# Earlier row gathers on the Pool queue, a fourth tile transposed by TensorE, and weight square sums folded on ScalarE

A Trainium2 kernel in raw Bass, reviewed for correctness before it was run.

## The reference

~~~python
import numpy as np
import jax
import jax.numpy as jnp
def _softmax(x, axis=-1):
    return jax.nn.softmax(x, axis=axis)
def _gelu(x):
    return jax.nn.gelu(x, approximate=True)
def _silu(x):
    return jax.nn.silu(x)
def _sigmoid(x):
    return jax.nn.sigmoid(x)
def _layernorm(x, axis=-1, eps=1e-05):
    m = jnp.mean(x, axis=axis, keepdims=True)
    v = jnp.var(x, axis=axis, keepdims=True)
    return (x - m) / jnp.sqrt(v + eps)
def _scatter_add(tgt, idx, src, axis=0):
    return tgt.at[idx].add(src)
def _segment_sum(src, seg, n):
    return jax.ops.segment_sum(src, seg, n)
kernel_name = 'mk_cond_resid_d1_seqx_r4_8c6c49'
def setup_inputs(seed: int=0):
    np.random.seed(seed)
    _w = jnp.asarray
    def _rec_inputs():
        import jax
        import jax.numpy as jnp
        _rk = jax.random.key(seed)
        x = -0.0002928 + 1 * jax.random.normal(jax.random.fold_in(_rk, 1), (64, 64, 256), jnp.float32)
        _lenS = 64 - jax.random.randint(jax.random.fold_in(_rk, 7), (64,), 0, max(1, 64 // 4) + 1, jnp.int32)
        _lenS2 = 64 - jax.random.randint(jax.random.fold_in(_rk, 8), (64,), 0, max(1, 64 // 4) + 1, jnp.int32)
        cond_256 = -0.106481 + 1.03144 * jax.random.normal(jax.random.fold_in(_rk, 11), (64, 64), jnp.float32)
        return (x, cond_256)
    x, cond_256 = _rec_inputs()
    def _L0_cond_setup():
        import jax, jax.numpy as jnp
        import numpy as np
        TOP_K = 2
        EPS = 1e-06
        B, S, H, G, E, M = (2, 512, 256, 64, 8, 512)
        key = jax.random.key(seed)
        ks = jax.random.split(key, 16)
        s_h = 1.0 / np.sqrt(H)
        s_g = 1.0 / np.sqrt(G)
        s_m = 1.0 / np.sqrt(M)
        return {'x': jax.random.normal(ks[0], (B, S, H), jnp.float32), 'genre_embed': jax.random.normal(ks[1], (B, 1, G), jnp.float32), 'rms_w': jnp.ones((H,), jnp.float32), 'wg_W': jax.random.normal(ks[2], (H, E), jnp.float32) * s_h, 'wg_b': jnp.zeros((E,), jnp.float32), 'gg_W': jax.random.normal(ks[3], (G, E), jnp.float32) * s_g, 'gg_b': jnp.zeros((E,), jnp.float32), 'W1': jax.random.normal(ks[4], (E, H, M), jnp.float32) * s_h, 'b1': jnp.zeros((E, M), jnp.float32), 'W2': jax.random.normal(ks[5], (E, M, M), jnp.float32) * s_m, 'b2': jnp.zeros((E, M), jnp.float32), 'W3': jax.random.normal(ks[6], (E, M, H), jnp.float32) * s_m, 'b3': jnp.zeros((E, H), jnp.float32)}
    _L0_cond_all = _L0_cond_setup()
    _L0_cond_in = {k: v for k, v in _L0_cond_all.items() if k in ('rms_w', 'wg_W', 'wg_b', 'gg_W', 'gg_b', 'W1', 'b1', 'W2', 'b2', 'W3', 'b3')}
    del _L0_cond_all
    return {'x': x, 'cond_256': cond_256, 'L0_cond_rms_w': _L0_cond_in['rms_w'], 'L0_cond_wg_W': _L0_cond_in['wg_W'], 'L0_cond_wg_b': _L0_cond_in['wg_b'], 'L0_cond_gg_W': _L0_cond_in['gg_W'], 'L0_cond_gg_b': _L0_cond_in['gg_b'], 'L0_cond_W1': _L0_cond_in['W1'], 'L0_cond_b1': _L0_cond_in['b1'], 'L0_cond_W2': _L0_cond_in['W2'], 'L0_cond_b2': _L0_cond_in['b2'], 'L0_cond_W3': _L0_cond_in['W3'], 'L0_cond_b3': _L0_cond_in['b3']}
def reference(x, cond_256, L0_cond_rms_w, L0_cond_wg_W, L0_cond_wg_b, L0_cond_gg_W, L0_cond_gg_b, L0_cond_W1, L0_cond_b1, L0_cond_W2, L0_cond_b2, L0_cond_W3, L0_cond_b3):
    import jax
    import jax.numpy as jnp
    def _L0_cond_ref(x, genre_embed, rms_w, wg_W, wg_b, gg_W, gg_b, W1, b1, W2, b2, W3, b3):
        import jax, jax.numpy as jnp
        import numpy as np
        TOP_K = 2
        EPS = 1e-06
        E = W1.shape[0]
        var = jnp.mean(x * x, axis=-1, keepdims=True)
        xn = rms_w * (x * jax.lax.rsqrt(var + EPS))
        gate = xn @ wg_W + wg_b + (genre_embed @ gg_W + gg_b)
        gate_w = jax.nn.softmax(gate, axis=-1)
        topk_w, topk_i = jax.lax.top_k(gate_w, TOP_K)
        cw = jnp.sum(jax.nn.one_hot(topk_i, E, dtype=x.dtype) * topk_w[..., None], axis=-2)
        h1 = jax.nn.relu(jnp.einsum('bsh,ehm->bsem', x, W1) + b1)
        h2 = jax.nn.relu(jnp.einsum('bsem,emn->bsen', h1, W2) + b2)
        out_e = jnp.einsum('bsen,enh->bseh', h2, W3) + b3
        return jnp.einsum('bseh,bse->bsh', out_e, cw)
    x = x + _L0_cond_ref(x, cond_256[:, None, :], L0_cond_rms_w, L0_cond_wg_W, L0_cond_wg_b, L0_cond_gg_W, L0_cond_gg_b, L0_cond_W1, L0_cond_b1, L0_cond_W2, L0_cond_b2, L0_cond_W3, L0_cond_b3)
    return x
_drawn_inputs = setup_inputs
def setup_inputs(seed=0):
    import zlib
    import numpy as np
    out = dict(_drawn_inputs(seed))
    spreads = {'L0_cond_rms_w': (1.0, 0.2),
     'L0_cond_wg_b': (0.0, 0.1),
     'L0_cond_gg_b': (0.0, 0.1),
     'L0_cond_b1': (0.0, 0.32),
     'L0_cond_b2': (0.0, 0.1),
     'L0_cond_b3': (0.0, 0.1)}
    factors = {}
    for name, (base, spread) in spreads.items():
        noise = np.random.default_rng([zlib.crc32(name.encode()), seed]).standard_normal(out[name].shape)
        drawn = base * np.exp(spread * noise) if base else spread * noise
        out[name] = jnp.asarray(drawn.astype(out[name].dtype))
    for name, factor in factors.items():
        out[name] = (out[name] * factor).astype(out[name].dtype)
    return out
~~~

## The kernel before

This version passed the check below.

Parts that the change does not touch are left out, as marked.

~~~python
from contextlib import ExitStack
import concourse.bass as bass
from concourse import mybir
ALU = mybir.AluOpType
ACT = mybir.ActivationFunctionType
AX = mybir.AxisListType
RED = bass.bass_isa.ReduceOp
F32 = mybir.dt.float32
F16 = mybir.dt.float16
I32 = mybir.dt.int32
U32 = mybir.dt.uint32
P = 128
E = 8
H = 256
M = 512
N = 4096
J = N // P
G = 64
KH = H // P
KM = M // P
T = 256
SUB = T // P
MOST = (2 * N - E) // P + E
FULL = 2 * N // T
PAIRS = (MOST - 2 * FULL + 1) // 2
TILES = FULL + PAIRS
COLS = TILES * SUB
NAMES = FULL + 2 * PAIRS
ROW = H + E
RING = 3
BY_PE = 3
CHUNK = 2048
CHUNKS = 2 * E
WE = 2 * CHUNK
W1_AT, W3_AT, W2_AT = 0, KH * M, KH * M + KM * H
STAGES = 3
PRM = 12 + H
TOP_LOG = 15
EPS = 1e-6
FAR = 1 << 20
BATCH = 8
RUN = 4
RUNS = 2 * BATCH // RUN
HALF = CHUNK // 2
LEAST = (2 * N // P - E) // 2
FIRST = -(-LEAST // E)
PAIRED_AT = LEAST + 1
AFTER = PAIRED_AT + PAIRS - 1
LAST = TILES - 1
TILE_AT = [*range(LEAST), *range(FULL - 1, LAST), *range(LEAST, FULL - 1), LAST]
assert sorted(TILE_AT) == list(range(TILES))
OWN_EARLY = {PAIRED_AT - 5: (0, 0), PAIRED_AT - 4: (1, 0), PAIRED_AT - 3: (0, 1), PAIRED_AT - 2: (1, 1)}
FRONT = 2
PACE = 3
PLACES = 6
PLACE = [0 if q == CHUNKS - 1 else q % PLACES for q in range(CHUNKS)]
BEFORE = [max([p for p in range(q) if PLACE[p] == PLACE[q]], default=None) for q in range(CHUNKS)]
LOWS_AT, SQUARES_AT, SUMS_AT, HIGHS_AT, PARAMETERS_AT = {1: 2, 2: 3}, {}, {0: 1}, {0: 2, 1: 3}, {0: 1}
for rank in range(FRONT, E):
    begin = PACE * (rank - FRONT)
    SQUARES_AT.update({begin: 2 * rank, begin + 1: 2 * rank + 1})
    SUMS_AT[begin + 2] = rank
    HIGHS_AT.update({begin + 2: 2 * rank, begin + 3: 2 * rank + 1})
    LOWS_AT.update({begin + 3: 2 * rank, begin + 4: 2 * rank + 1})
    PARAMETERS_AT[begin + 3] = rank
    assert begin + 4 <= -(-LEAST * rank // E) - 2
assert max(LOWS_AT) < min(OWN_EARLY)
BATCHES = 2 * J // BATCH
SPAN = 2 * BATCH
LOWS_OF = {q: i for i, q in LOWS_AT.items()}
LOAD_AT = [None if BEFORE[q] is None or BEFORE[q] not in LOWS_OF else LOWS_OF[BEFORE[q]] + 1 for q in range(CHUNKS)]
ROWS_AT = {1: (BY_PE, BY_PE + 1), **{i: (i + RING,) for i in range(BY_PE - 1, TILES - RING)}}
assert sorted(n for at in ROWS_AT.values() for n in at) == list(range(BY_PE, TILES))
EARLY = 8
OUT_PARTS = 8
OUT_EARLY = 3
WARM_START = 24
WARM_TILES = 16
WARM_LAYER = 24
BIAS, MANT = 127, 23
XT = 4
POWERS = (0, J // 4, J // 2, 3 * J // 4, 7 * J // 8, J)
FLOOR = 1.5 * 2.0 ** 23 * T
FLOOR_P = 1.5 * 2.0 ** 23 * P
QUAD = 4
Q4 = J // 4
def build_moe(nc, x, small_in, cond_in, weights, b3, out):
    x_ext = nc.dram_tensor("x_ext", (N + 1, ROW), F32, kind="Internal").ap()
    with ExitStack() as ctx:
        def sb(name, shape, dt):
            return ctx.enter_context(nc.sbuf_tensor(name, shape, dt))
        def sem(name):
            return ctx.enter_context(nc.semaphore(name))
# ... lines 94 to 98 left out
        ident = sb("ident", [P, P], F32)
        tab_from = sb("tab_from", [P, COLS], I32)
        tab_to = sb("tab_to", [P, COLS], I32)
        etile = sb("etile", [P, NAMES], I32)
        order = sb("order", [P, E], I32)
        cfrom = sb("cfrom", [P, RING, SUB], I32)
        cto = sb("cto", [P, RING, SUB], I32)
        cw = sb("cw", [P, RING, SUB], F32)
# ... lines 107 to 197 left out
        peaks = w_lo[:, 5 * WE:5 * WE + 2 * P].bitcast(F32)
        def unread(first, n):
            return w_hi[:, first:first + n].bitcast(mybir.dt.bfloat16)
        def chunk_scale(q, a):
# ... lines 202 to 256 left out
        bank = [ctx.enter_context(nc.psum_tensor(f"bank{b}", [P, 512], F32)) for b in range(5)]
        y_banks = ctx.enter_context(nc.psum_tensor("y_banks", [P, SUB, 512], F32))
        bank += [y_banks[:, u, :] for u in range(SUB)]
        bank.append(ctx.enter_context(nc.psum_tensor("bank7", [P, 512], F32)))
# ... lines 261 to 287 left out
        s_order = sem("s_order")
        s_wsq = sem("s_wsq")
        s_sum = sem("s_sum")
        s_act = sem("s_act")
        s_whole = sem("s_whole")
# ... lines 293 to 309 left out
        s_m1 = sem("s_m1")
        s_dense = sem("s_dense")
        s_ext = sem("s_ext")
        s_sx = sem("s_sx")
        s_from = sem("s_from")
        s_tab = sem("s_tab")
        s_names = sem("s_names")
        s_pow = sem("s_pow")
        s_sums = sem("s_sums")
        s_rs = sem("s_rs")
        s_own = sem("s_own")
        s_idx = sem("s_idx")
        s_own1 = sem("s_own1")
        s_own2 = sem("s_own2")
        s_prm = sem("s_prm")
        s_cw = sem("s_cw")
        s_xg = [sem(f"s_xg{s}") for s in range(RING)]
        s_xp = sem("s_xp")
        s_xp0 = sem("s_xp0")
        s_xhi0 = sem("s_xhi0")
        s_xs0 = sem("s_xs0")
        s_xhi = sem("s_xhi")
        s_xs = sem("s_xs")
        s_xt = sem("s_xt")
        s_l1 = sem("s_l1")
# ... lines 335 to 337 left out
        s_l2 = sem("s_l2")
        s_h2f = sem("s_h2f")
        s_h2h = sem("s_h2h")
        s_h2 = sem("s_h2")
        s_l3 = sem("s_l3")
        s_y32 = sem("s_y32")
        s_y = sem("s_y")
        s_add = sem("s_add")
        def wait_lows(engine, q):
            engine.wait_ge(s_low, 2 * (q + 1))
        def wait_staged(engine, q):
            engine.wait_ge(s_w[PLACE[q]], 16 * PLACE[:q + 1].count(PLACE[q]))
        block = ctx.enter_context(nc.Block())
        @block.sync
        def _(sp):
            for c in range(Q4):
                js = J // Q4
                if c == 1:
                    sp.dma_start(packed[:, :], small_in).then_inc(s_small, 16)
                sp.dma_start(area[:, c * js * H:(c + 1) * js * H],
                             x.rearrange("(p j) h -> p (j h)", p=P)[:, c * js * H:(c + 1) * js * H])\
                  .then_inc(s_x[c], 16)
            for n in range(OUT_PARTS):
                first, size = n * N // OUT_PARTS, N // OUT_PARTS
                at_row = first + (1 if first >= N // 2 else 0)
                sp.dma_start(x_ext[at_row:at_row + size, 0:H], x[first:first + size, :]).then_inc(s_ext, 16)
            sp.dma_start(x_ext[N // 2:N // 2 + 1, 0:H], x[0:1, :]).then_inc(s_ext, 16)
            sp.dma_start(x_ext[N // 2:N // 2 + 1, H:ROW], x[0:1, 0:E]).then_inc(s_ext, 16)
            def copy_out(first, end):
                for n in range(first, end):
                    rows = slice(n * N // OUT_PARTS, (n + 1) * N // OUT_PARTS)
                    sp.dma_start(out[rows, :], x[rows, :]).then_inc(s_out0, 16)
# ... lines 370 to 391 left out
                load(q)
            sp.wait_ge(s_xg[1], SUB * 16)
            for q in range(2 * FRONT, PLACES):
                load(q)
            copy_out(OUT_EARLY, OUT_PARTS)
            for q in range(PLACES, CHUNKS):
                if LOAD_AT[q] is None:
                    load(q)
            for i in range(TILES):
                for q in range(PLACES, CHUNKS):
                    if LOAD_AT[q] == i:
                        load(q)
                for n in ROWS_AT.get(i, ()):
                    transpose_rows(n)
        @block.gpsimd
        def _(pool):
            chain = [0]
            def link(ins):
                chain[0] += 1
                ins.then_inc(s_pool, 1)
                pool.wait_ge(s_pool, chain[0])
            link(pool.memset(ident[:, :], 0.0))
            pool.affine_select(out=ident[:, :], in_=ident[:, :], compare_op=ALU.not_equal, fill=1.0,
                               base=0, pattern=[[-1, P]], channel_multiplier=1).then_inc(s_cid, 1)
            link(pool.memset(halves[:, :], -0.5))
            pool.memset(ones16[:, :], 1.0).then_inc(s_const, 1)
            link(pool.memset(ones32[:, :], 1.0))
            link(pool.memset(act_bias[:, 0:1], 1.5 * BIAS))
            link(pool.memset(act_bias[:, 1:2], TOP_LOG * 2.0 ** MANT))
# ... lines 421 to 423 left out
            pool.iota(rank[:, :], pattern=[[-1, E]], base=E, channel_multiplier=0,
                      allow_small_or_imprecise_dtypes=True).then_inc(s_const, 1)
            def power_of_two(to, exponent, square):
                link(pool.tensor_scalar(exponent, square.bitcast(I32), -0.5 * 2.0 ** -MANT, 1.5 * BIAS,
# ... lines 428 to 432 left out
            link(pool.iota(tokv[:, :], pattern=[[1, J]], base=-N // 2, channel_multiplier=J,
                           allow_small_or_imprecise_dtypes=True))
            link(pool.tensor_scalar(tokv[P // 2:P, :], tokv[P // 2:P, :], 1.0, None, ALU.add))
            pool.tensor_copy(values[:, 0:J], tokv[:, :])
            pool.tensor_copy(values[:, J:2 * J], tokv[:, :]).then_inc(s_const, 1)
            pool.iota(i_rank[:, :], pattern=[[1, E]], base=0, channel_multiplier=0,
                      allow_small_or_imprecise_dtypes=True).then_inc(s_const, 1)
            pool.iota(i_half[:, :], pattern=[[P, 2 * PAIRS + 1]], base=FULL * T - P, channel_multiplier=0,
                      allow_small_or_imprecise_dtypes=True).then_inc(s_const, 1)
            pool.iota(i_tile[:, 0:LEAST], pattern=[[T, LEAST]], base=0, channel_multiplier=0,
                      allow_small_or_imprecise_dtypes=True)
            pool.iota(i_tile[:, LEAST:PAIRED_AT], pattern=[[T, 1]], base=(FULL - 1) * T, channel_multiplier=0,
                      allow_small_or_imprecise_dtypes=True)
            pool.iota(i_tile[:, PAIRED_AT:PAIRED_AT + 2 * PAIRS], pattern=[[T, PAIRS], [0, 2]], base=FULL * T,
                      channel_multiplier=0, allow_small_or_imprecise_dtypes=True).then_inc(s_const, 1)
            pool.iota(i_tile[:, PAIRED_AT + 2 * PAIRS:], pattern=[[T, NAMES - PAIRED_AT - 2 * PAIRS]], base=LEAST * T,
                      channel_multiplier=0, allow_small_or_imprecise_dtypes=True).then_inc(s_const, 1)
            pool.iota(iota_one, pattern=[[-1, P]], base=0, channel_multiplier=0,
                      allow_small_or_imprecise_dtypes=True).then_inc(s_iota, 1)
            for first, end, base_at in ((0, LEAST, 0), (LEAST, AFTER, (FULL - 1) * T), (AFTER, LAST, LEAST * T),
                                        (LAST, TILES, LAST * T)):
# ... lines 454 to 512 left out
            def wait_free(i):
                pool.wait_ge(s_xp if i < BY_PE else s_xs, i + 1)
            def copy_columns(to, table, i, signal):
                pool.tensor_copy(to, table[:, bass.ds(i * SUB, SUB)]).then_inc(signal, 1)
            def gather(i, s, rows):
                for u in range(halves_of(i)):
                    pool.indirect_dma_start(
# ... lines 520 to 522 left out
            def copy_parameters(i, s):
# ... lines 524 to 533 left out
                return experts
            def copy_weights(i, s, experts):
                pool.wait_ge(s_xg[s], gathered(i) * 16)
                for u, e in enumerate(experts):
# ... lines 538 to 541 left out
            def add_rows(i, s):
                for u in range(halves_of(i)):
                    if paired(i) and u:
                        pool.wait_ge(s_add, (i * SUB + u) * 16)
                        pool.sem_inc(s_own, 1)
                    if by_halves(i):
                        pool.wait_ge(s_y, 2 * i + 2 + u)
                        pool.sem_inc(s_own, 1)
                    pool.indirect_dma_start(
                        out=out, out_offset=bass.IndirectOffsetOnAxis(ap=cto[:, s, u:u + 1].bitcast(U32), axis=0),
                        in_=yb[:, s, u, :], in_offset=None, bounds_check=N - 1, oob_is_err=False,
                        compute_op=ALU.add,
                    ).then_inc(s_add, 16)
            def gather_next(i, s):
                wait_free(i)
                copy_columns(cfrom[:, s, :], tab_from, i + RING, s_idx)
            def next_parameters(i, s):
                if i + RING == PAIRED_AT:
                    pool.wait_ge(s_wsq, 4 * E)
                if i + RING < TILES:
                    experts_of.append(copy_parameters(i + RING, s))
            def step(i, s, first=False, late=None, next2=True, next4=True):
                s1, s2 = (s + 1) % RING, (s + 2) % RING
                copy_columns(cto[:, s, :], tab_to, i, s_idx)
                if next4:
                    gather_next(i + 1, s1)
                    pool.wait_ge(s_idx, 2 * i + 3)
                    pool.sem_inc(s_own, 1)
                    gather(i + 1 + RING, s1, cfrom[:, s1, :])
                else:
                    looked = TILES - RING - 1
                    pool.wait_ge(s_idx, 2 * looked + (i - looked) + 2)
                if not by_halves(i):
                    pool.wait_ge(s_y, 2 * i + 3)
                    pool.sem_inc(s_own, 1)
                    next_parameters(i, s)
                if first:
                    pool.wait_ge(s_out0, OUT_PARTS * 16)
                else:
                    pool.wait_ge(s_add, i * SUB * 16)
                    pool.sem_inc(s_own, 1)
                add_rows(i, s)
                if by_halves(i):
                    next_parameters(i, s)
                if next2:
                    copy_weights(i + 2, s2, experts_of[i + 2])
                if late is not None:
                    link(parameters(late))
            pool.wait_ge(s_ext, (OUT_PARTS + 4) * 16)
            pool.wait_ge(s_from, 1)
            experts_of = []
            for i in range(RING):
                gather(i, i, tab_from[:, i * SUB:(i + 1) * SUB])
                if i == 0:
                    pool.wait_ge(s_whole, 1)
                    pool.wait_ge(s_order, 1)
                    link(parameters(0))
                    experts_of.append(copy_parameters(0, 0))
            for i in range(1, RING):
                experts_of.append(copy_parameters(i, i))
            for i in range(2):
                copy_weights(i, i, experts_of[i])
            gather_next(0, 0)
            pool.wait_ge(s_idx, 1)
            pool.sem_inc(s_own, 1)
            gather(RING, 0, cfrom[:, 0, :])
            pool.wait_ge(s_tab, 1)
            for i in range(TILES):
                step(i, i % RING, first=(i == 0), late=PARAMETERS_AT.get(i),
                     next2=i + 2 < TILES, next4=i + 1 + RING < TILES)
            pool.wait_ge(s_add, MOST * 16)
        @block.scalar
        def _(act):
            act.dma_start(cond_g[:, :], cond_in).then_inc(s_small, 16)
            for j in range(J):
                if j % 4 == 0:
                    act.wait_ge(s_x[j // 4], 16)
                act.activation(unread(j * H, H), x_sb[:, j, :], ACT.Square,
                               accum_out=ssq[:, j:j + 1]).then_inc(s_ssq, 1)
            chain = [0]
            def link(ins):
                chain[0] += 1
                ins.then_inc(s_act, 1)
                act.wait_ge(s_act, chain[0])
            def squares(q):
                wait_staged(act, q)
                for a in range(2):
                    n = 2 * q + a
                    if q < 2 * FRONT:
                        junk = unread(n * HALF, HALF)
                    else:
                        act.wait_ge(s_wsq, n)
                        junk = unread_late
                    act.activation(junk, staged(q)[:, a * HALF:(a + 1) * HALF], ACT.Square,
                                   accum_out=wsq[:, q // 2, 2 * (q % 2) + a:2 * (q % 2) + a + 1]).then_inc(s_wsq, 1)
            def weight_scales(e):
                act.wait_ge(s_sum, e + 1)
                if e == 0:
                    act.activation(whole, ps_whole, ACT.Copy).then_inc(s_whole, 1)
                act.activation(fsq[:, e, :], ps_sums, ACT.Copy)
                link(act.activation(expo[:, e, 0:3], ps_sums.bitcast(I32), ACT.Identity,
                                    scale=-0.5 * 2.0 ** -MANT, bias=act_bias[:, 0:1]))
                link(act.activation(scale[:, e, 0:3].bitcast(I32), expo[:, e, 0:3], ACT.Identity,
                                    scale=2.0 ** MANT, bias=act_bias[:, 1:2]))
                act.sem_inc(s_wsc, 1)
            def high_parts(q):
                for a in range(2):
# ... lines 649 to 661 left out
            for h in range(2):
                first = h * (N // 2 + 1)
                act.dma_start(x_ext[first:first + N // 2, H:ROW].rearrange("(p j) e -> p j e", j=J),
                              je(dense)[h * P // 2:(h + 1) * P // 2]).then_inc(s_ext, 16)
            squares(0)
# ... lines 667 to 669 left out
            high_parts(1)
            def x_high(i):
                if i == 0:
                    for k, came, signal in ((0, s_xp0, s_xhi0), (1, s_xp, s_xhi)):
# ... lines 674 to 676 left out
                    return
                if i < BY_PE:
                    act.wait_ge(s_xp, i + 1)
                    act.activation(xt(i)[:, 0, :], ps_x[:, :], ACT.Copy, scale=sx).then_inc(s_xhi, 1)
                    return
                act.wait_ge(s_xg[i % RING], gathered(i) * 16)
                if i > BY_PE:
                    act.wait_ge(s_xt, (i - BY_PE) * 16)
                act.activation(rows_of(i, 0), xg[:, i % RING, 0:halves_of(i), 0:H], ACT.Copy, scale=sx).then_inc(s_xhi, 1)
            def activate(i, slot, layer):
# ... lines 687 to 689 left out
                if two(i):
                    for u in range(SUB):
                        act.wait_ge(done, 2 * i + u + 1)
                        prm_u = parameters_of(i, slot, u)
                        for m in range(KM):
                            ins = act.activation(to[:, m * T + u * P:m * T + (u + 1) * P],
                                                 ps_h[layer][u][:, m * P:(m + 1) * P], ACT.Relu,
                                                 bias=prm_u[:, 4 + 4 * layer + m:5 + 4 * layer + m],
                                                 scale=prm_u[:, layer:layer + 1])
                            if m % 2:
                                ins.then_inc(signal, 1)
                    return
                for b in range(2):
                    act.wait_ge(done, 2 * i + b + 1)
                    parts, wide = (halves_of(i), P) if paired(i) else (1, T)
                    for a in range(2):
                        m = 2 * b + a
                        for u in range(parts):
                            prm_u = parameters_of(i, slot, u)
                            ins = act.activation(to[:, m * T + u * wide:m * T + (u + 1) * wide],
                                                 ps_h[layer][b][:, a * T + u * wide:a * T + (u + 1) * wide], ACT.Relu,
                                                 bias=prm_u[:, 4 + 4 * layer + m:5 + 4 * layer + m],
                                                 scale=prm_u[:, layer:layer + 1])
                        ins.then_inc(signal, 1)
            def weigh(i, slot):
                act.wait_ge(s_cw, i + 1)
                for u in range(halves_of(i)):
                    act.wait_ge(s_y32, pieces_before(i) + 2 + (u if by_halves(i) else 0))
                    act.activation(yb[:, slot, u, :], y32[:, u * H:(u + 1) * H], ACT.Copy,
                                   scale=cw[:, slot, u:u + 1]).then_inc(s_y, 1)
            def step(i, s, squared=None, high=None, next1=True):
                activate(i, s, 1)
                if next1:
                    activate(i + 1, (s + 1) % RING, 0)
                if i == 0:
                    x_high(2)
                for n in ROWS_AT.get(i, ()):
                    x_high(n)
                if high is not None:
                    if high % 2 == 0:
                        weight_scales(high // 2)
                    if high // 2 == E - 1:
                        wait_lows(act, 10)
                    high_parts(high)
                if squared is not None:
                    squares(squared)
                weigh(i, s)
            act.wait_ge(s_from, 1)
            act.wait_ge(s_sx, 1)
            act.sem_inc(s_y, 1)
            x_high(0)
            squares(2)
            activate(0, 0, 0)
            squares(3)
            x_high(1)
            for i in range(TILES):
                step(i, i % RING, squared=SQUARES_AT.get(i), high=HIGHS_AT.get(i), next1=i + 1 < TILES)
        @block.vector
        def _(dve):
            chain = [0]
# ... lines 750 to 908 left out
            def later_half_columns(r, between=None):
# ... lines 910 to 916 left out
                dve.tensor_tensor(hot_c[:, r], hot_c[:, r], values[:, span].rearrange("p (g n) -> p g n", n=RUN)
                                  .unsqueeze(2).to_broadcast(late), ALU.mult).then_inc(s_hotc, 1)
            def early_rows():
                dve.wait_ge(s_inv, BATCHES)
                dve.tensor_scalar(tab_from[:, 0:EARLY], ps_early, float(N // 2), None, ALU.add).then_inc(s_from, 1)
            for r in range(2 * J // SPAN):
                later_half_columns(r, between=early_rows if r == 0 else None)
            def tables():
# ... lines 925 to 933 left out
                dve.tensor_tensor(tab_to[:, :], code, pad, ALU.add).then_inc(s_tab, 1)
            def x_low(i):
                if i == 0:
                    for k, came, signal in ((0, s_xhi0, s_xs0), (1, s_xhi, s_xs)):
# ... lines 938 to 967 left out
            def finish_halves(i, slot):
                dve.wait_ge(s_y, 2 * i + 1)
                for u in range(halves_of(i)):
                    dve.wait_ge(s_l3, pieces_before(i) + 1 + u)
                    dve.scalar_tensor_tensor(y32[:, u * H:(u + 1) * H], ps_y[:, u, :], parameters_of(i, slot, u)[:, 2:3],
                                             parameters_of(i, slot, u)[:, 12:PRM], ALU.mult, ALU.add).then_inc(s_y32, 1)
            def copy_weights(i, u, layer):
                done, signal, first, wide = ((s_l1, s_own1, W1_AT, KH * M), (s_l2, s_own2, W2_AT, KM * M))[layer]
                if i > PAIRED_AT:
                    before = i - 1 if i < AFTER else AFTER - 1
                    dve.wait_ge(done, 2 * before + u + 1)
                name = dve.value_load(etile[0:1, name_at(i, u):name_at(i, u) + 1], min_val=0, max_val=E - 1)
                for part, w in zip(own_weights(u)[layer], (w_hi, w_lo)):
                    ins = dve.tensor_copy(part, w[:, bass.ds(name * WE + first, wide)])
                ins.then_inc(signal, 1)
            def step(i, s, late=None, next1=True, next2=True):
                split(i, 1)
                if next1 and two(i) and two(i + 1):
                    copy_weights(i + 1, 0, 1)
                if next1:
                    split(i + 1, 0)
                if next1 and two(i) and two(i + 1):
                    copy_weights(i + 1, 1, 1)
                if i == 0:
                    x_low(2)
                for n in ROWS_AT.get(i, ()):
                    x_low(n)
                if next2 and i + 2 > PAIRED_AT and two(i + 2):
                    for u in range(SUB):
                        copy_weights(i + 2, u, 0)
                if i in OWN_EARLY:
                    copy_weights(PAIRED_AT, *OWN_EARLY[i])
                if i in (AFTER, AFTER + 1):
                    copy_weights(LAST, 0, i - AFTER)
                if late is not None:
                    low_parts(late)
                if by_halves(i):
                    finish_halves(i, s)
                else:
                    finish(i, s)
            dve.wait_ge(s_sx, 1)
            dve.sem_inc(s_y32, 1)
            low_parts(0, (0,))
            x_low(0)
            low_parts(1)
            split(0, 0)
            low_parts(0, (1,))
            x_low(1)
            tables()
            experts_of_tiles()
            for i in range(TILES):
                step(i, i % RING, late=LOWS_AT.get(i),
                     next1=i + 1 < TILES, next2=i + 2 < TILES)
        @block.tensor
        def _(pe):
            def keep_busy(n, operand, unused):
                for _ in range(n):
                    nc.tensor.matmul(unused[:, 0:operand.shape[-1]], operand[:, 0:P], operand, start=True, stop=True)
            def transposes(jq):
                pe.wait_ge(s_x[jq], 16)
                for k in range(KH):
# ... lines 1029 to 1031 left out
                    for d in range(4):
                        ins = nc.tensor.transpose(bank[u % 4][:, d * P:(d + 1) * P],
                                                  x_sb[:, 4 * jq + d, k * P:(k + 1) * P], ident[:, :])
                    ins.then_inc(s_xtp, 1)
            def gates(jq):
                q = jq % QUAD
                for k in range(KH):
                    u = KH * jq + k
                    pe.wait_ge(s_xts, u + 1)
                    for d in range(4):
                        ins = nc.tensor.matmul(bank[4 + jq // QUAD][d * QUAD * E:(d + 1) * QUAD * E, 0:P], wgs[:, k, q, :],
                                               xT[:, u % XT, d * P:(d + 1) * P],
                                               start=(q == 0 and k == 0), stop=(q == QUAD - 1 and k == KH - 1),
                                               tile_position=(0, d * QUAD * E))
                    ins.then_inc(s_gmm, 1)
            def gates_back(h):
                pe.wait_ge(s_gts, h + 1)
                return nc.tensor.transpose(ps_gate[h], gates_t[:, h, :], ident[:, :])
            def weight_sums(e):
                pe.wait_ge(s_wsq, 4 * (e + 1))
                if e == 0:
                    pe.wait_ge(s_part, 1)
                    nc.tensor.matmul(ps_whole, ones32[:, :], part, start=True, stop=True)
                else:
                    pe.wait_ge(s_wsc, e)
                nc.tensor.matmul(ps_sums, ones32[:, :], wsq[:, e, 0:3], start=True, stop=False)
                nc.tensor.matmul(ps_sums[:, 2:3], ones32[:, :], wsq[:, e, 3:4], start=False, stop=True)\
                  .then_inc(s_sum, 1)
            pe.wait_ge(s_const, 1)
            keep_busy(WARM_START, ones16[:, :], bank[7])
            pe.wait_ge(s_cid, 1)
            transposes(0)
            for jq in range(1, Q4):
                transposes(jq)
                if jq == 1:
                    pe.wait_ge(s_wgs, 1)
                    nc.tensor.matmul(ps_genre, cond_s, ggw_s, start=True, stop=True).then_inc(s_genre, 1)
                gates(jq - 1)
                if jq == QUAD + 1:
                    gates_back(0)
            gates(Q4 - 1)
            gates_back(1).then_inc(s_gate, 1)
            pe.wait_ge(s_diag, 1)
            nc.tensor.matmul(ps_peaks, ones32[:, :], peaks, start=True, stop=True).then_inc(s_peaks, 1)
            pe.wait_ge(s_const, 7)
            pe.wait_ge(s_sel, 1)
            nc.tensor.matmul(ps_behind, behind[:, :], rowtot, start=True, stop=True)
            nc.tensor.matmul(ps_total, ones16[:, :], rowtot, start=True, stop=True).then_inc(s_cnt, 1)
            for b in range(BATCHES):
                pe.wait_ge(s_hot, b + 1)
                for n in range(BATCH):
                    column = b * BATCH + n
                    ins = nc.tensor.matmul(ps_early, hot_r[:, b, :, n],
                                           hot_e[:, column // RUN, :, column % RUN],
                                           start=(column == 0), stop=(column == 2 * J - 1))
                ins.then_inc(s_inv, 1)
            weight_sums(0)
            for r in range(2 * J // SPAN):
                pe.wait_ge(s_hotc, r + 1)
                for n in range(SPAN):
                    column = r * SPAN + n
                    ins = nc.tensor.matmul(ps_late, hot_r[:, column // BATCH, :, column % BATCH],
                                           hot_c[:, r, n // RUN, :, n % RUN],
                                           start=(column == 0), stop=(column == 2 * J - 1))
                ins.then_inc(s_late, 1)
            def transpose_x(i, slot, turn):
                pe.wait_ge(s_xg[slot], (turn * SUB - SUB + halves_of(i)) * 16)
                if i > 0:
                    pe.wait_ge(s_xs, i)
# ... lines 1101 to 1120 left out
            def halves_of_layer(own, chunks, parts, banks, signal, copied, ready):
                hi, lo = parts
                for u in range(SUB):
# ... lines 1124 to 1132 left out
                    ins.then_inc(signal, 1)
            def products(w, wide, own, first, chunks, parts, banks, m, ks):
                hi, lo = parts
                for k in ks:
# ... lines 1137 to 1182 left out
            def layer2(i, w):
# ... lines 1184 to 1197 left out
                pe.wait_ge(s_h1, 2 * i + 2)
                products(*tile, 0, late)
                products(*tile, 1, early + late).then_inc(s_l2, 1)
                if i == 0:
                    transpose_x(1, 1, 1)
                products(*tile, 2, late)
                products(*tile, 3, early + late).then_inc(s_l2, 1)
            def layer3_pair(i, w):
                pe.wait_ge(s_y32, pieces_before(i) + 1)
                for u in range(SUB):
                    pe.wait_ge(s_h2, 2 * i + 1 + u)
                    for k in range(KM):
                        cols = slice(k * T + u * P, k * T + (u + 1) * P)
                        for n, (hp, wp) in enumerate(((h2_hi, w_hi), (h2_hi, w_lo), (h2_lo, w_hi))):
                            ins = nc.tensor.matmul(
                                ps_y[:, u, :], hp[:, cols], wp[:, bass.ds(w[u % len(w)] + (W3_AT + k * H), H)],
                                start=(k == 0 and n == 0), stop=(k == KM - 1 and n == 2))
                    ins.then_inc(s_l3, 1)
            def layer3(i, w):
# ... lines 1217 to 1219 left out
                for part in range(2):
                    pe.wait_ge(s_h2, 2 * i + 1 + part)
                    for u in range(halves_of(i)):
                        for k in (2 * part, 2 * part + 1):
                            cols = slice(k * T + u * P, k * T + (u + 1) * P)
                            for n, (hp, wp) in enumerate(((h2_hi, w_hi), (h2_hi, w_lo), (h2_lo, w_hi))):
                                ins = nc.tensor.matmul(
                                    ps_y[:, u, :], hp[:, cols], wp[:, bass.ds(w[0] + (W3_AT + k * H), H)],
                                    start=(k == 0 and n == 0), stop=(k == KM - 1 and n == 2))
                        if part and (by_halves(i) or u == SUB - 1):
                            ins.then_inc(s_l3, 1)
            def step(i, s, turn, sums=None, next1=True):
                w = weights_at(i)
                layer2(i, w)
                if sums is not None:
                    weight_sums(sums)
                if next1:
                    layer1(i + 1, weights_at(i + 1))
                if two(i):
                    layer3_pair(i, w)
                else:
                    layer3(i, w)
                if i == 0:
                    transpose_x(i + 2, (s + 2) % RING, turn + (s + 2) // RING + 1)
            keep_busy(WARM_TILES, ones16[:, :], bank[2])
            pe.wait_ge(s_from, 1)
            transpose_x(0, 0, 1)
            keep_busy(WARM_LAYER, ones16[:, :], bank[2])
            layer1(0, weights_at(0))
            keep_busy(WARM_LAYER, ones16[:, :], bank[2])
            for i in range(TILES):
                step(i, i % RING, i // RING, sums=SUMS_AT.get(i), next1=i + 1 < TILES)
def kernel(x, cond_256, L0_cond_rms_w, L0_cond_wg_W, L0_cond_wg_b, L0_cond_gg_W, L0_cond_gg_b,
           L0_cond_W1, L0_cond_b1, L0_cond_W2, L0_cond_b2, L0_cond_W3, L0_cond_b3):
# ... lines 1254 to 1276 left out
    arrays = {name: np.ascontiguousarray(a) for name, a in arrays.items()}
    nc = bacc.Bacc("TRN2", target_bir_lowering=False, num_devices=1)
    args = [nc.dram_tensor(f"in_{name}", a.shape, F32, kind="ExternalInput").ap() for name, a in arrays.items()]
    out = nc.dram_tensor("out", (N, H), F32, kind="ExternalOutput").ap()
# ... lines 1281 to 1284 left out
~~~

## The change

The change takes the row gathers off the critical path. From the fourth trip on, Pool issues the gather for tile i+5 at trip i, copying the combine weights of tile i+2 out of the slot just before that slot is refilled. A fourth tile is transposed by TensorE, so the DMA-transpose pipeline starts on one regular schedule. ScalarE adds the two halves of the W2 square sums, so one matmul per expert is enough, and the block ends without a GpSimd drain.

~~~diff
--- before.py
+++ after.py
@@ -27,9 +27,9 @@
 COLS = TILES * SUB
 NAMES = FULL + 2 * PAIRS
 ROW = H + E
 RING = 3
-BY_PE = 3
+BY_PE = 4
 CHUNK = 2048
 CHUNKS = 2 * E
 WE = 2 * CHUNK
 W1_AT, W3_AT, W2_AT = 0, KH * M, KH * M + KM * H
@@ -41,8 +41,9 @@
 BATCH = 8
 RUN = 4
 RUNS = 2 * BATCH // RUN
 HALF = CHUNK // 2
+SUMS = 5
 LEAST = (2 * N // P - E) // 2
 FIRST = -(-LEAST // E)
 PAIRED_AT = LEAST + 1
 AFTER = PAIRED_AT + PAIRS - 1
@@ -68,10 +69,11 @@
 BATCHES = 2 * J // BATCH
 SPAN = 2 * BATCH
 LOWS_OF = {q: i for i, q in LOWS_AT.items()}
 LOAD_AT = [None if BEFORE[q] is None or BEFORE[q] not in LOWS_OF else LOWS_OF[BEFORE[q]] + 1 for q in range(CHUNKS)]
-ROWS_AT = {1: (BY_PE, BY_PE + 1), **{i: (i + RING,) for i in range(BY_PE - 1, TILES - RING)}}
-assert sorted(n for at in ROWS_AT.values() for n in at) == list(range(BY_PE, TILES))
+ROWS_AT = {i: i + RING for i in range(BY_PE - RING, TILES - RING)}
+GATHERS_AT = {0: (RING + 1,), 1: (RING + 2,), 2: (RING + 3, RING + 4), **{i: (i + RING + 2,) for i in range(3, TILES - RING - 2)}}
+assert [n for at in GATHERS_AT.values() for n in at] == list(range(RING + 1, TILES))
 EARLY = 8
 OUT_PARTS = 8
 OUT_EARLY = 3
 WARM_START = 24
@@ -318,8 +320,9 @@
         s_sums = sem("s_sums")
         s_rs = sem("s_rs")
         s_own = sem("s_own")
         s_idx = sem("s_idx")
+        s_cfrom = sem("s_cfrom")
         s_own1 = sem("s_own1")
         s_own2 = sem("s_own2")
         s_prm = sem("s_prm")
         s_cw = sem("s_cw")
@@ -346,9 +349,9 @@
         def wait_lows(engine, q):
             engine.wait_ge(s_low, 2 * (q + 1))
         def wait_staged(engine, q):
             engine.wait_ge(s_w[PLACE[q]], 16 * PLACE[:q + 1].count(PLACE[q]))
-        block = ctx.enter_context(nc.Block())
+        block = ctx.enter_context(nc.Block(no_gpsimd_drain=True))
         @block.sync
         def _(sp):
             for c in range(Q4):
                 js = J // Q4
@@ -400,10 +403,10 @@
             for i in range(TILES):
                 for q in range(PLACES, CHUNKS):
                     if LOAD_AT[q] == i:
                         load(q)
-                for n in ROWS_AT.get(i, ()):
-                    transpose_rows(n)
+                if i in ROWS_AT:
+                    transpose_rows(ROWS_AT[i])
         @block.gpsimd
         def _(pool):
             chain = [0]
             def link(ins):
@@ -551,27 +554,27 @@
                         out=out, out_offset=bass.IndirectOffsetOnAxis(ap=cto[:, s, u:u + 1].bitcast(U32), axis=0),
                         in_=yb[:, s, u, :], in_offset=None, bounds_check=N - 1, oob_is_err=False,
                         compute_op=ALU.add,
                     ).then_inc(s_add, 16)
-            def gather_next(i, s):
-                wait_free(i)
-                copy_columns(cfrom[:, s, :], tab_from, i + RING, s_idx)
+            def gather_into(n):
+                s = n % RING
+                wait_free(n - RING)
+                copy_columns(cfrom[:, s, :], tab_from, n, s_cfrom)
+                pool.wait_ge(s_cfrom, n - RING + 1)
+                pool.sem_inc(s_own, 1)
+                gather(n, s, cfrom[:, s, :])
             def next_parameters(i, s):
                 if i + RING == PAIRED_AT:
-                    pool.wait_ge(s_wsq, 4 * E)
+                    pool.wait_ge(s_wsq, SUMS * E)
                 if i + RING < TILES:
                     experts_of.append(copy_parameters(i + RING, s))
-            def step(i, s, first=False, late=None, next2=True, next4=True):
-                s1, s2 = (s + 1) % RING, (s + 2) % RING
+            def step(i, s, first=False, late=None, next2=True):
                 copy_columns(cto[:, s, :], tab_to, i, s_idx)
-                if next4:
-                    gather_next(i + 1, s1)
-                    pool.wait_ge(s_idx, 2 * i + 3)
-                    pool.sem_inc(s_own, 1)
-                    gather(i + 1 + RING, s1, cfrom[:, s1, :])
-                else:
-                    looked = TILES - RING - 1
-                    pool.wait_ge(s_idx, 2 * looked + (i - looked) + 2)
+                if next2 and i > 1:
+                    copy_weights(i + 2, (s + 2) % RING, experts_of[i + 2])
+                for n in GATHERS_AT.get(i, ()):
+                    gather_into(n)
+                pool.wait_ge(s_idx, i + 1)
                 if not by_halves(i):
                     pool.wait_ge(s_y, 2 * i + 3)
                     pool.sem_inc(s_own, 1)
                     next_parameters(i, s)
@@ -582,10 +585,10 @@
                     pool.sem_inc(s_own, 1)
                 add_rows(i, s)
                 if by_halves(i):
                     next_parameters(i, s)
-                if next2:
-                    copy_weights(i + 2, s2, experts_of[i + 2])
+                if i < 2:
+                    copy_weights(i + 2, (s + 2) % RING, experts_of[i + 2])
                 if late is not None:
                     link(parameters(late))
             pool.wait_ge(s_ext, (OUT_PARTS + 4) * 16)
             pool.wait_ge(s_from, 1)
@@ -600,16 +603,13 @@
             for i in range(1, RING):
                 experts_of.append(copy_parameters(i, i))
             for i in range(2):
                 copy_weights(i, i, experts_of[i])
-            gather_next(0, 0)
-            pool.wait_ge(s_idx, 1)
-            pool.sem_inc(s_own, 1)
-            gather(RING, 0, cfrom[:, 0, :])
+            gather_into(RING)
             pool.wait_ge(s_tab, 1)
             for i in range(TILES):
                 step(i, i % RING, first=(i == 0), late=PARAMETERS_AT.get(i),
-                     next2=i + 2 < TILES, next4=i + 1 + RING < TILES)
+                     next2=i + 2 < TILES)
             pool.wait_ge(s_add, MOST * 16)
         @block.scalar
         def _(act):
             act.dma_start(cond_g[:, :], cond_in).then_inc(s_small, 16)
@@ -624,17 +624,21 @@
                 ins.then_inc(s_act, 1)
                 act.wait_ge(s_act, chain[0])
             def squares(q):
                 wait_staged(act, q)
+                e = q // 2
                 for a in range(2):
                     n = 2 * q + a
                     if q < 2 * FRONT:
                         junk = unread(n * HALF, HALF)
                     else:
-                        act.wait_ge(s_wsq, n)
+                        act.wait_ge(s_wsq, n + e)
                         junk = unread_late
                     act.activation(junk, staged(q)[:, a * HALF:(a + 1) * HALF], ACT.Square,
-                                   accum_out=wsq[:, q // 2, 2 * (q % 2) + a:2 * (q % 2) + a + 1]).then_inc(s_wsq, 1)
+                                   accum_out=wsq[:, e, 2 * (q % 2) + a:2 * (q % 2) + a + 1]).then_inc(s_wsq, 1)
+                if q % 2:
+                    act.wait_ge(s_wsq, SUMS * (e + 1) - 1)
+                    act.activation(wsq[:, e, 2:3], wsq[:, e, 2:3], ACT.Identity, bias=wsq[:, e, 3:4]).then_inc(s_wsq, 1)
             def weight_scales(e):
                 act.wait_ge(s_sum, e + 1)
                 if e == 0:
                     act.activation(whole, ps_whole, ACT.Copy).then_inc(s_whole, 1)
@@ -720,12 +724,12 @@
             def step(i, s, squared=None, high=None, next1=True):
                 activate(i, s, 1)
                 if next1:
                     activate(i + 1, (s + 1) % RING, 0)
-                if i == 0:
-                    x_high(2)
-                for n in ROWS_AT.get(i, ()):
-                    x_high(n)
+                if i + 2 < BY_PE:
+                    x_high(i + 2)
+                if i in ROWS_AT:
+                    x_high(ROWS_AT[i])
                 if high is not None:
                     if high % 2 == 0:
                         weight_scales(high // 2)
                     if high // 2 == E - 1:
@@ -987,12 +991,12 @@
                 if next1:
                     split(i + 1, 0)
                 if next1 and two(i) and two(i + 1):
                     copy_weights(i + 1, 1, 1)
-                if i == 0:
-                    x_low(2)
-                for n in ROWS_AT.get(i, ()):
-                    x_low(n)
+                if i + 2 < BY_PE:
+                    x_low(i + 2)
+                if i in ROWS_AT:
+                    x_low(ROWS_AT[i])
                 if next2 and i + 2 > PAIRED_AT and two(i + 2):
                     for u in range(SUB):
                         copy_weights(i + 2, u, 0)
                 if i in OWN_EARLY:
@@ -1047,17 +1051,15 @@
             def gates_back(h):
                 pe.wait_ge(s_gts, h + 1)
                 return nc.tensor.transpose(ps_gate[h], gates_t[:, h, :], ident[:, :])
             def weight_sums(e):
-                pe.wait_ge(s_wsq, 4 * (e + 1))
+                pe.wait_ge(s_wsq, SUMS * (e + 1))
                 if e == 0:
                     pe.wait_ge(s_part, 1)
                     nc.tensor.matmul(ps_whole, ones32[:, :], part, start=True, stop=True)
                 else:
                     pe.wait_ge(s_wsc, e)
-                nc.tensor.matmul(ps_sums, ones32[:, :], wsq[:, e, 0:3], start=True, stop=False)
-                nc.tensor.matmul(ps_sums[:, 2:3], ones32[:, :], wsq[:, e, 3:4], start=False, stop=True)\
-                  .then_inc(s_sum, 1)
+                nc.tensor.matmul(ps_sums, ones32[:, :], wsq[:, e, 0:3], start=True, stop=True).then_inc(s_sum, 1)
             pe.wait_ge(s_const, 1)
             keep_busy(WARM_START, ones16[:, :], bank[7])
             pe.wait_ge(s_cid, 1)
             transposes(0)
@@ -1234,8 +1236,10 @@
                 if sums is not None:
                     weight_sums(sums)
                 if next1:
                     layer1(i + 1, weights_at(i + 1))
+                if 0 < i < BY_PE - 2:
+                    transpose_x(i + 2, (s + 2) % RING, turn + (s + 2) // RING + 1)
                 if two(i):
                     layer3_pair(i, w)
                 else:
                     layer3(i, w)
~~~

## The check

The check is the build for the chip, then a run in the instruction-level simulator with its race detector on. The run must end, and the outputs must be finite and agree with the reference within bounds. The ways it can end:

A. it passes
B. a data race: two accesses to the same memory (SBUF, PSUM or DRAM) that nothing orders, a PSUM bank conflict among them
C. a semaphore race: a wait that different increments can meet, or an increment or clear that is not ordered with a wait and can change what the wait sees
D. deadlock or hang: instructions wait on each other for ever, whether the build finds the cycle, the simulator stops, or the run times out
E. NaN or inf turns up in an output or on the way
F. wrong values: finite, but they differ from the reference by more than the check allows
G. a read of memory that was never written or still holds another tile's data, or an access out of bounds
H. the build refuses the kernel: no space, an operand or instruction that the hardware rules do not allow, or a check of the builder such as low-precision accumulation
I. the chip stops the program with an error

## The review, before the run

**Schedules.** With TILES = 36, `ROWS_AT` maps 1→4 through 32→35. `GATHERS_AT` gives 4; 5; 6 and 7; then 8 through 35 at trips 3 to 30. Both cover every tile once.

**s_wsq.** Each expert gives 2+2+1 = 5 increments. For q=2e the wait `n + e` is 5e+a, and for q=2e+1 it is 5e+2+a. The fold waits for 5e+4 and brings the count to 5e+5, which PE awaits. Pool's `SUMS * E` = 40 is the total. The in-place Identity with a `[P,1]` bias is ordered by that wait, and the sums are unchanged.

**s_idx and s_cfrom.** `s_idx` now counts only `cto` copies, so i+1 is right. `s_cfrom` reaches n-2 at gather n, which matches `n - RING + 1`.

**Tile 3 by PE.** The step-1 call is `transpose_x(3, 0, 2)`, which waits for `s_xg[0]` at 64, meaning gathers 0 and 3. Its `s_xs >= 3` wait frees `ps_x` from tile 2. It follows layer1(2) in PE order, so an older `xt` slot is free. `ps_x` fills a bank, and the old order of transposing tile 2 before ScalarE read the sums already kept `ps_sums` out of that bank.

**xg reuse.** Gather i+5 overwrites tile i+2's slot. `wait_free(i+2)` covers ACT and DVE, and `copy_weights(i+2)` now precedes it on Pool, with the later `s_cfrom` wait closing that read. At trip 2, gather 6 follows `copy_weights(3)` from trip 1, and gather 7 follows `copy_weights(4)`.

**Deadlock.** Pool trip i waits for `x_low(i+2)` from DVE trip i-1. That needs gather i+2, issued at trip i-2 or earlier. No cycle.

**cw and cto reuse.** At the start of trip i, Pool has seen `s_y >= 2i+1`, so weigh(i-1) has read its `cw` slot. It has also seen `s_add >= (i-1)*32`, so the `cto` slot from trip i-3 is free.

**yb reuse: the least trusted place.** `weigh(i)` on ScalarE writes `yb[:, slot, u, :]` with slot i%3. The accumulating DMA of `add_rows(i-3)` reads that slot through `in_=yb[:, s, u, :]`. `weigh` waits only on `s_cw >= i + 1` and `s_y32`; visible waits on `s_add` are all on Pool.

- Before, `copy_weights(i+2)` ran at the end of trip i, after `pool.wait_ge(s_add, i * SUB * 16)`. So `s_cw` also announced that `add_rows(i-1)`, the slot's old reader, was finished.
- Now, for i > 1, it runs at the top of trip i. The last wait was `(i-1)*SUB*16`, which covers only `add_rows(i-2)`.
- First case: `copy_weights(4)` at trip 2 has behind it only `s_add >= 32`, which is `add_rows(0)`. `weigh(4)` overwrites slot 1, read by `add_rows(1)`. The wait for 64 comes later in trip 2.

Other paths do not close it. Parameters for tile 5 are copied at trip 2 before its `s_add` wait. Gathers 6 and 7, which `x_high` awaits before `weigh(4)`, are also issued before it.

The Trainium skill's "DMA: Bandwidth & Descriptors" says a later descriptor's completion on the same queue of one engine implies only that earlier ones finished reading. Even granting that through later gathers, the tail is bare. The last gather is issued at trip 30, `add_rows(32)` at trip 32, and `copy_weights(35)` opens trip 33 before `s_add >= 33*32`. `weigh(35)` overwrites slot 2 with nothing ordering it after that read. In time the DMA probably finishes first, so values would look right, but the race detector should object.

**Rest.** Pool's last wait, `s_add >= MOST * 16`, covers every add, so dropping the drain looks harmless, provided the builder accepts the argument.

Chances: A 11%, B 79%, C 3%, D 2%, E 0.5%, F 1.5%, G 1%, H 1.5%, I 0.5%.

Forecast: B

## The result

The version failed with a data race.

~~~text
RaceCondition: Single-core race (core 0)
WRITE(area) without proper synchronization with prior op READ(area) that updates s_add to 1024, but this WRITE only waited on s_add >= 1008. The prior op is SDMA packets on SWDGE queue 0 (qPoolDynamic) engines 0,1,2,3,4,5,6,7,8,9,10,11,12,13,14,15 (#134 on engine 0).
Prior Instruction I-3021 :  PL DMACopy out=[dt.float32@out_set:[[256, 4096], [1, 256]]] in=[dt.float32@area_set+7472:[[8240, 128], [1, 256]], dt.uint32@cto_set+3:[[6, 128], [1, 1]], R[Pool_val_4095_3019]] queue=qPoolDynamic mode=Copy oob_is_err=False cce_op=AluOpType.add single_packet=False ant_dge_precooked=False  update:S[s_add]+=16
Current Instruction I-4147 : ACT Activation wait:S[s_y32]>=41 out=[dt.float32@area_set+7472:[[8240, 128], [1, 256]]] in=[dt.float32@area_set+6448:[[8240, 128], [1, 256]], 0, dt.float32@cw_set+3:[[6, 128], [1, 1]], 0] func=ActivationFunctionType.Copy  update:S[s_y]++1
~~~

## The repair

A later version passed the same check. Against the failing version:

~~~diff
--- before.py
+++ after.py
@@ -711,18 +711,20 @@
                         for u in range(parts):
                             prm_u = parameters_of(i, slot, u)
                             ins = act.activation(to[:, m * T + u * wide:m * T + (u + 1) * wide],
                                                  ps_h[layer][b][:, a * T + u * wide:a * T + (u + 1) * wide], ACT.Relu,
                                                  bias=prm_u[:, 4 + 4 * layer + m:5 + 4 * layer + m],
                                                  scale=prm_u[:, layer:layer + 1])
                         ins.then_inc(signal, 1)
             def weigh(i, slot):
                 act.wait_ge(s_cw, i + 1)
+                if i >= RING:
+                    act.wait_ge(s_add, (i - RING + 1) * SUB * 16)
                 for u in range(halves_of(i)):
                     act.wait_ge(s_y32, pieces_before(i) + 2 + (u if by_halves(i) else 0))
                     act.activation(yb[:, slot, u, :], y32[:, u * H:(u + 1) * H], ACT.Copy,
                                    scale=cw[:, slot, u:u + 1]).then_inc(s_y, 1)
             def step(i, s, squared=None, high=None, next1=True):
                 activate(i, s, 1)
                 if next1:
                     activate(i + 1, (s + 1) % RING, 0)
                 if i + 2 < BY_PE:
~~~

## Why

**The fault.** `weigh(i)` on ScalarE writes `yb[:, slot, u, :]`. The accumulating DMA of `add_rows(i - RING)` reads the same slot through `in_=yb[:, s, u, :]`. Before the repair, `weigh` itself waited only for `s_cw >= i + 1` and for `s_y32`. Whether the old reader had finished reached ScalarE indirectly, through Pool's program order.

**What carried it before.** `copy_weights(i + 2, ...)` came near the end of trip i, after `pool.wait_ge(s_add, i * SUB * 16)`. The wait inside `weigh(i + 2)` on `s_cw` therefore also meant that the adds of tiles up to i-1 were done, and tile i-1 is the slot's previous user. The change moves that call to the top of the trip for `i > 1`, ahead of that wait.

**The arithmetic of the message.**
- Each tile before the last has two adds (`MOST` = 71 = 35*2 + 1). The update to 1024 is add 64, which is tile 31, second half.
- The operand `cto_set+3` agrees: slot 1, half 1, and 31 % 3 = 1.
- The writer uses `cw_set+3`, the same slot and half. The only later tile in slot 1 is 34, so it is `weigh(34)` with u = 1.
- `copy_weights(34)` comes near the top of Pool's trip 32. The wait for 32*2*16 = 1024 stands later in that trip.
- Pool's last earlier wait on `s_add` is inside `add_rows(31)`: `pool.wait_ge(s_add, (i * SUB + u) * 16)` gives 63*16 = 1008. That is the 1008 in the message. It covers the first half of tile 31 and not the second.

**Why so late in the run.** The same gap is open from `weigh(4)` on, yet no earlier pair was reported. A likely reason is other ordering.
- For `weigh(i)` up to i = 32, ScalarE has already waited in `x_high(i + 3)` for a gather that Pool issued after `add_rows(i - 3)`. The last such gather goes out in trip 30.
- For `weigh(33)`, the parameters of tile 34 may carry the needed 992, if tile 31 counts as `by_halves`.

Both readings are inferred. The checker does not print its rule for DMAs on one queue, and `by_halves` and `copy_parameters` are left out.

**The repair.** Both added lines belong to it, and nothing else is in the diff. `act.wait_ge(s_add, (i - RING + 1) * SUB * 16)` makes the writer wait for the reader itself: 32*32 = 1024 for tile 34 and 33*32 = 1056 for tile 35.

The count is unambiguous. `add_rows(i)` is issued only after `s_add` has reached i*32, so no later add can supply the increments. In the printed code the wait does not block the add it waits for: what that add needs from ScalarE, `weigh(i - 3)` and work before it, is earlier in ScalarE's order. This is a cure, and the repaired version passed.

`weigh(35)` against `add_rows(32)` has the same gap by the code. The run stopped before it could show it.

## On a chip

It could do harm: if the add's DMA is still reading when ScalarE overwrites the slot, wrong rows are accumulated into `out`, without any error. By the code nothing orders the two, and the Trainium skill's "DMA: Bandwidth & Descriptors" gives the completion semaphore as the ordering a kernel author has. The time between them spans several tiles' work, so a hit may be rare; nothing shown measures it.

## The review in hindsight

The forecast was right, and so was the cause. The deciding step was to ask what else the old place of `copy_weights` carried: "So `s_cw` also announced that `add_rows(i-1)`, the slot's old reader, was finished." Comparing the `s_add` wait in front of the call before and after the change then exposed the gap.

Two details did not match the report. The review put `weigh(4)` forward as "First case", but the run reported nothing before tile 34; the gather path that the review itself allowed for probably covers it.

It also wrote that the last wait "was `(i-1)*SUB*16`". That skips the wait inside `add_rows` for paired tiles, `(i * SUB + u) * 16`, which is where 1008 comes from. For `weigh(34)` the review's formula gives 992; reading that line would have given 1008, which leaves the second half of tile 31 as the bare part. The `weigh(35)` that the review named for the tail comes after it.

## What to carry to other kernels

When an instruction that signals another engine is moved earlier, list every wait that stood before it. Each one may have been passed on through that signal, and a consumer may depend on it for a buffer the signal does not name.

For a ring slot read by a DMA, let the next writer wait on the DMA's completion semaphore itself, and check that no other DMA's increments can meet the count it waits for. Check the last trips separately, because DMAs that may supply ordering by accident, such as the gathers here, can stop before the ring does.
